# A change to a kernel

A Trainium2 kernel in raw Bass. Each change is traced through the code before it is run; then its result is given, and at the end why.

## The inputs

The reference program's inputs, by name, type and shape:

~~~text
x: float32 [6250, 128]
src: int32 [106250]
dst: int32 [106250]
edge_attr_3: float32 [106250, 3]
edge_attr_64: float32 [106250, 64]
edge_weight: float32 [106250]
L0_gnn_virt_h: float32 [1, 128]
L0_gnn_virt_edge_index: int32 [2, 1]
L0_gnn_Wq: float32 [128, 128]
L0_gnn_bq: float32 [128]
L0_gnn_Wk: float32 [128, 128]
L0_gnn_bk: float32 [128]
L0_gnn_Wv: float32 [128, 128]
L0_gnn_bv: float32 [128]
L1_gnn_W1n: float32 [128, 128]
L1_gnn_b1n: float32 [128]
L1_gnn_W2n: float32 [128, 128]
L1_gnn_b2n: float32 [128]
L1_gnn_W1e: float32 [64, 128]
L1_gnn_b1e: float32 [128]
L1_gnn_W2e: float32 [128, 128]
L1_gnn_b2e: float32 [128]
L1_gnn_gin_eps: float32 []
L1_gnn_rms_w: float32 [128]
L2_gnn_W_up0: float32 [32, 32]
L2_gnn_W_up1: float32 [32, 32]
L2_gnn_mlp_w0: float32 [8, 64]
L2_gnn_mlp_b0: float32 [64]
L2_gnn_mlp_w1: float32 [64, 64]
L2_gnn_mlp_b1: float32 [64]
L2_gnn_mlp_w2: float32 [64, 128]
L2_gnn_mlp_b2: float32 [128]
L2_gnn_W_out0: float32 [64, 32]
L2_gnn_W_out1: float32 [64, 32]
L3_gnn_W_src: float32 [128, 128]
L3_gnn_b_src: float32 [128]
L3_gnn_W_dst: float32 [128, 128]
L3_gnn_b_dst: float32 [128]
L3_gnn_W_v: float32 [128, 128]
L3_gnn_b_v: float32 [128]
~~~

## The kernel

This version passes the check below. Parts that the changes do not touch are left out, as marked.

~~~python
from contextlib import ExitStack
import concourse.bass as bass
from concourse import mybir
P = 128
N_NODES = 6250
N_EDGES = 106250
D = 128
BLOCK = 4
STREAMS = 4
X_TILES = 12
N_TILES = -(-N_NODES // P)
N_CHUNKS = -(-N_EDGES // P)
GROUP = 4
ROUND = 10
SPAN = 5
N_GROUPS = -(-(N_CHUNKS + N_TILES - 1) // (GROUP * ROUND)) * ROUND
N_ITEMS = GROUP * N_GROUPS
ITEM_TILES = -(-N_ITEMS // P)
ITEMS_PAD = ITEM_TILES * P
N_BLOCKS = -(-N_TILES // BLOCK)
LONG_ROUND, MSG_ROUND = 20, 16
LEAD0, LEAD2 = 7, 6
CHUNK_GROUPS = -(-N_CHUNKS // GROUP)
BEHIND = (N_TILES - 1 + GROUP - 1) // GROUP
# ... lines 25 to 28 left out
MUL, NB, RH = 32, 8, 64
SQ3 = 3.0 ** 0.5
AVG = 16.0
FAR = 1 << 20
STEP = 2.0 ** 106
# ... lines 34 to 37 left out
I32 = mybir.dt.int32
BF16 = mybir.dt.bfloat16
ALU = mybir.AluOpType
ACT = mybir.ActivationFunctionType
AX = mybir.AxisListType
DVE_ENGINE = mybir.EngineType.DVE
PE_ENGINE = mybir.EngineType.PE
# ... lines 45 to 50 stand in the diff
W2 = 256
W3 = 256
SIDE = 256
ACC_W = 3 * D
class Counter:
    def __init__(self, sem, by=1, base=0):
        self.sem, self.by, self.base, self.at, self.per, self.round = sem, by, base, 0, 0, 0
    def did(self, instruction):
        instruction.then_inc(self.sem, self.by)
        self.at += self.by
        return self, self.at
def wait(engine, *marks):
    last = {}
    for counter, at in marks:
        last[counter] = max(at, last.get(counter, 0))
    for counter, at in last.items():
        engine.wait_ge(counter.sem, counter.round * counter.per + (counter.base + at))
class Phase(ExitStack):
    def __init__(self, nc, tag, earlier):
        super().__init__()
        self.nc, self.tag, self.sems, self.earlier = nc, tag, [], earlier
    def sb(self, name, shape, dt=F32):
        return self.enter_context(self.nc.sbuf_tensor(f"{self.tag}_{name}", shape, dt))
    def sem(self, name):
        self.sems.append(self.nc.alloc_semaphore(f"{self.tag}_{name}"))
        return self.sems[-1]
    def end(self):
        self.earlier.extend(self.sems)
# ... lines 79 to 108 left out
def build(nc, a):
    PE, V, A, G, SP = nc.tensor, nc.vector, nc.scalar, nc.gpsimd, nc.sync
    ENGINES = (PE, V, A, G, SP)
    earlier, cleared = [], Counter(nc.alloc_semaphore("cleared"))
# ... lines 113 to 115 left out
    item_rows = dram("item_rows", [3, ITEMS_PAD], I32)
# ... lines 117 to 121 left out
    kv_t = dram("kv_t", [N_TILES * P, 2 * D])
    x1_t = dram("x1_t", [N_TILES * P, D + 1])
    up_t = dram("up_t", [N_TILES * P, D])
    fsv_t = dram("fsv_t", [N_TILES * P, 2 * D])
    def by_tile(table):
        return table.rearrange("(t p) d -> p t d", p=P)
    def carry(engine, sem):
        engine.sem_inc(sem, 1)
    def sb(ctx, name, shape, dt=F32):
        return ctx.enter_context(nc.sbuf_tensor(name, shape, dt))
    x = sb(root, "x", [P, N_TILES, D])
    acc = sb(root, "acc", [P, N_TILES, ACC_W])
    local = sb(root, "local", [P, ITEMS_PAD])
    src = sb(root, "src", [P, ITEMS_PAD + SPAN * GROUP], I32)
    inv_root_deg = sb(root, "inv_root_deg", [P, N_TILES])
    w_sdv, b_sdv = (sb(root, n, [P, 3 * D]) for n in ("w_sdv", "b_sdv"))
    src_c = sb(root, "src_c", [P, ITEM_TILES * P], I32)
    of_nodes = sb(root, "of_nodes", [P, 7, D])
    w2e, w1n, w2n, w_up, b2e, b2n, rms_w = (of_nodes[:, n, :] for n in range(7))
    w_out = sb(root, "w_out", [P, 2, D])
    b1n, eps1 = sb(root, "b1n", [P, 1]), sb(root, "eps1", [P, 1])
    ident = sb(root, "ident", [P, P])
    node_iota = sb(root, "node_iota", [P, P])
    ones_col = sb(root, "ones_col", [P, 1])
    tile_of = sb(root, "tile_of", [1, ITEMS_PAD], I32)
    node_step = sb(root, "node_step", [P, 1])
    banks = root.enter_context(nc.psum_tensor("banks", [P, 8, 512], F32))
    bank = [banks[:, i, :] for i in range(8)]
    def side(tiles):
        return acc[:, tiles, SIDE:SIDE + D]
    def vec_row(v):
        return v.rearrange("(a n) -> a n", a=1).to_broadcast([P, v.shape[0]])
    def vec_col(v):
# ... lines 155 to 162 stand in the diff
        d_head, d_out, d_rows, d_tile, d_ints, d_chunks = (
            dma(n) for n in ("d_head", "d_out", "d_rows", "d_tile", "d_ints", "d_chunks"))
        firsts = sb(ctx, "firsts", [P, ITEM_TILES, 2], I32)
        lasts = sb(ctx, "lasts", [P, ITEM_TILES, 1], I32)
        m = v.did(V.memset(firsts[:], 0))
        m = v.did(V.memset(lasts[:], 0))
        wait(SP, m)
        whole = N_CHUNKS // P
        rest = N_CHUNKS - whole * P
        with nc.allow_non_contiguous_dma(reason="a few destinations of each chunk"):
            for to, cols in ((firsts, slice(0, 2)), (lasts, slice(P, P + 1))):
                of = a["int_rows"][:, cols]
# ... lines 175 to 182 stand in the diff
        for n, name in enumerate(("k", "v", "q")):
            A.dma_start(w_qkv[:, n * D:(n + 1) * D], a[f"L0_gnn_W{name}"]).then_inc(loaded_qkv, 16)
            A.dma_start(b_qkv[:, n * D:(n + 1) * D], vec_row(a[f"L0_gnn_b{name}"])).then_inc(loaded_qkv, 16)
        iota_i = sb(ctx, "iota_i", [P, ITEMS_PAD], I32)
        item_i = sb(ctx, "item_i", [P, ITEM_TILES], I32)
        m1 = g.did(G.iota(iota_i[:], pattern=[[1, ITEMS_PAD]], base=0, channel_multiplier=0))
        m2 = g.did(G.iota(item_i[:], pattern=[[P, ITEM_TILES]], base=0, channel_multiplier=1))
        ones, above = sb(ctx, "ones", [P, P]), sb(ctx, "above", [P, P])
        g.did(G.memset(ident[:], 0.0))
        g.did(G.memset(ones_col[:], 1.0))
        m3 = g.did(G.memset(ones[:], 1.0))
# ... lines 194 to 199 stand in the diff
        iota = sb(ctx, "iota", [P, ITEMS_PAD])
        item_no = sb(ctx, "item_no", [P, ITEM_TILES])
        wait(V, m1, m2)
        m_iota = v.did(V.tensor_copy(iota[:], iota_i[:]))
        m = v.did(V.tensor_copy(item_no[:], item_i[:]))
        v.did(V.tensor_copy(node_iota[:], iota_i[:, 0:P]))
        wait(V, m)
        v.did(V.tensor_scalar(node_step[:], item_no[:, 0:1], STEP, None, ALU.mult))
        yield V, 1.5
        tiles_i = sb(ctx, "tiles_i", [P, 3, ITEM_TILES], I32)
# ... lines 210 to 218 left out
        m = v.did(V.tensor_scalar(upto[:], tiles[:, 2, :], float(N_TILES - 1), 1.0, ALU.min, ALU.add))
        ma = v.did(V.memset(found_by[:, :, 0:1], 1.0))
        mb = v.did(V.scalar_tensor_tensor(out=found_by[:, :, 1:2], in0=tiles[:, 1, :].unsqueeze(2), scalar=-1.0,
                                          in1=tiles[:, 0, :].unsqueeze(2), op0=ALU.add, op1=ALU.subtract))
        mc = v.did(V.tensor_scalar(padding[:], item_no[:], float(N_CHUNKS), float(FAR), ALU.is_ge, ALU.mult))
        wait(V, m)
        m = v.did(V.tensor_tensor(count[:], upto[:], tiles[:, 1, :], ALU.subtract))
# ... lines 226 to 230 left out
        m_upto = v.did(V.tensor_tensor(upto[:], upto[:], count[:], ALU.subtract))
# ... lines 232 to 235 left out
        before = sb(ctx, "before", [P, ITEM_TILES])
# ... lines 237 to 241 left out
        for k in range(ITEM_TILES):
            yield V, 0.6
            m = v.did(V.tensor_scalar(hit[:, k, :], iota[:], before[:, k:k + 1], None, ALU.is_ge))
        yield PE, 6.0
        wait(PE, m, ma, mb)
        for n in range(ITEM_TILES):
            for k in range(ITEM_TILES):
                m = PE.matmul(bank[7][:, 2 * n:2 * n + 2], hit[:, k, n * P:(n + 1) * P], found_by[:, k, :],
                              start=(k == 0), stop=(k == ITEM_TILES - 1))
# ... lines 251 to 259 stand in the diff
        wait(V, m)
# ... lines 261 to 327 stand in the diff
            yield A, 0.7
            wait(A, m)
            copied[n % 2] = act.did(A.activation((local, src)[k][:, lo * P:hi * P], to, ACT.Copy))
        yield A, 1.0
        wait(A, rows_in)
        m = act.did(A.activation(rows_f[:], rows_i[:], ACT.Copy))
        for n, lo in enumerate((0, 4)):
            hi = min(lo + 4, ITEM_TILES)
            to = bank[6 + n][:, 0:(hi - lo) * P]
            yield PE, 1.0
            wait(PE, m, copied[n])
            for q in range(lo, hi):
                mt = PE.transpose(to[:, (q - lo) * P:(q - lo + 1) * P], rows_f[:, q, :], ident[:])
# ... lines 341 to 343 left out
            copied[n] = act.did(A.activation(src_c[:, lo * P:hi * P], to, ACT.Copy))
        yield V, 1.2
        wait(V, m_near)
        m_reset = v.did(V.tensor_tensor(reset[:], near[:, :, 0:P], near[:, :, 1:], ALU.subtract))
        v.did(V.memset(src[:, ITEMS_PAD:], 0))
        yield SP, 0.9
# ... lines 350 to 355 stand in the diff
    class Stream:
        def __init__(self, ctx, number, n_streams):
            self.ctx, self.number = ctx, number
            self.pe, self.v, self.act, self.g = (Counter(ctx.sem(f"{n}{number}")) for n in ("pe", "v", "act", "g"))
            self.out = Counter(ctx.sem(f"out{number}"), 16)
            self.small = self.sb("small", [P, 5, BLOCK])
            self.stats = self.sb("stats", [P, BLOCK, 6])
            self.mean_var = self.sb("mean_var", [P, BLOCK, 2])
            self.n_banks = 2 if n_streams <= STREAMS else 1
            self.bank = [bank[self.n_banks * number + n % self.n_banks] for n in range(2)]
        def sb(self, name, shape, dt=F32):
            return self.ctx.sb(f"{name}{self.number}", shape, dt)
        def start(self, block):
            self.first = block * BLOCK
            self.size = min(BLOCK, N_TILES - self.first)
            self.own = slice(self.first, self.first + self.size)
# ... lines 372 to 374 left out
        def enter(self, engine):
            if engine not in self.entered:
                self.entered.append(engine)
                wait(engine, *self.last_block)
        def rows_are_out(self, engine):
            wait(engine, *self.last_out)
        def flat(self, n):
            return self.bank[n][:, 0:self.size * P]
        def wide(self, n):
            return self.flat(n).rearrange("p (t d) -> p t d", d=P)
        def transpose(self, of, to, n, ready=()):
            yield PE, 0.14 * self.size
            self.enter(PE)
            wait(PE, *ready)
            for j in range(self.size):
                m = PE.transpose(self.bank[n][:, j * P:(j + 1) * P], of(j), ident[:])
            m = self.pe.did(m)
            yield A, 0.6
            self.enter(A)
            wait(A, m)
            return self.act.did(A.activation(sliced(to, self), self.wide(n), ACT.Copy))
        def project(self, pairs, n, ready):
            yield PE, 0.25 * self.size * len(pairs)
            wait(PE, *ready)
# ... lines 399 to 403 left out
        def inverse_root(self, of, factor, eps, ready):
            col, root_of = (self.small[:, n, 0:self.size] for n in (0, 1))
            yield V, 0.15
            wait(V, *ready)
            m = self.v.did(V.tensor_scalar(col, of, factor, eps, ALU.mult, ALU.add))
            yield A, 0.25
            self.enter(A)
# ... lines 411 to 415 left out
        def layernorm(self, z, to, ready):
            yield V, 0.35 * self.size
            wait(V, *ready)
            for j in range(self.size):
                m = self.v.did(V.bn_stats(self.stats[:, j, :], z[:, j, :]))
            wait(V, m)
            for j in range(self.size):
                m = self.v.did(V.bn_aggr(self.mean_var[:, j, :], self.stats[:, j, :]))
            m = yield from self.inverse_root(self.mean_var[:, 0:self.size, 1], 1.0, LN_EPS, [m])
            wait(V, m)
            m = self.v.did(V.scalar_tensor_tensor(out=self.small[:, 4, 0:self.size], in0=self.mean_var[:, 0:self.size, 0],
                                                  scalar=-1.0, in1=self.small[:, 0, 0:self.size], op0=ALU.mult,
                                                  op1=ALU.mult))
            yield A, 0.4 * self.size
            self.rows_are_out(A)
            wait(A, m)
            for j in range(self.size):
                m = self.act.did(A.activation(to(j), z[:, j, :], ACT.Identity, scale=self.small[:, 0, j:j + 1],
                                              bias=self.small[:, 4, j:j + 1]))
            return m
        def project3(self, xt, ready, w, bias, first, rest):
            done = []
            for j in range(self.size):
                ps = self.bank[j % 2]
                yield PE, 0.7
                before = 2 * (j - self.n_banks)
                wait(PE, *(ready if before < 0 else done[before:before + 2]))
                m = self.pe.did(PE.matmul(ps[:, 0:3 * D], xt[:, j, :], w, start=True, stop=True))
                yield V, 0.7
                if j == 0:
                    self.enter(V)
                    self.rows_are_out(V)
                wait(V, m)
# ... lines 449 to 455 stand in the diff
                    k.start(b)
                    yield from steps()
            def age(s):
                return chained[s].first if chained[s] else -1
            streams = [Stream(ctx, s, n_streams) for s in range(n_streams)]
            chained = [None] * bool(also) + streams
            closing = []
            chains = ([also(ctx, closing)] if also else []) + [blocks(k, make(k)) for k in streams]
            upcoming = [next(chain) for chain in chains]
            chain_free, engine_free = [0.0] * bool(also) + [begin] * n_streams, {e: 0.0 for e in ENGINES}
            while any(upcoming):
                at, _, s = min((max(chain_free[s], engine_free[step[0]]), age(s), s)
                               for s, step in enumerate(upcoming) if step)
                engine, weight = upcoming[s]
# ... lines 470 to 475 stand in the diff
            for e in ENGINES:
                wait(e, *closing)
            ctx.end()
    def spread(col, width=D):
# ... lines 480 to 494 stand in the diff
                    PE.wait_ge(made_ident, 1)
                    PE.wait_ge(loaded_qkv, 96)
                for n in range(k.first // X_TILES, (k.first + k.size - 1) // X_TILES + 1):
                    PE.wait_ge(loaded_x[n], 16)
# ... lines 499 to 513 stand in the diff
            zs = k.sb("zs", [P, 2, BLOCK, HEADS0])
            def by_head(t):
                return t.rearrange("p t (h c) -> p t h c", h=HEADS0)
            def steps():
                deg, inv = k.small[:, 2, 0:k.size], inv_root_deg[:, k.own]
                yield V, 0.6
                k.enter(V)
                m = k.v.did(V.tensor_scalar(zs[:, 0, 0:k.size], acc[:, k.own, D:D + HEADS0], 1e-6, None, ALU.add))
                mb = k.v.did(V.tensor_scalar(deg, acc[:, k.own, D + HEADS0], 1.0, None, ALU.max))
                wait(V, m)
                m = k.v.did(V.reciprocal(zs[:, 1, 0:k.size], zs[:, 0, 0:k.size]))
                yield A, 0.25
                k.enter(A)
                wait(A, mb)
                ma = k.act.did(A.activation(k.small[:, 3, 0:k.size], deg, ACT.Sqrt))
                yield V, 0.7
                wait(V, m)
                m = k.v.did(V.tensor_tensor(by_head(sliced(z, k)), by_head(acc[:, k.own, 0:D]),
                                            zs[:, 1, 0:k.size].unsqueeze(3).to_broadcast([P, k.size, HEADS0, HDIM0]),
                                            ALU.mult))
                yield G, 1.4
                k.enter(G)
                wait(G, m)
                m = k.g.did(G.tensor_tensor(sliced(z, k), sliced(z, k), x[:, k.own, :], ALU.add))
                yield V, 0.4
                k.rows_are_out(V)
                wait(V, ma)
                mr = k.v.did(V.reciprocal(inv, k.small[:, 3, 0:k.size]))
                wait(V, mr)
                k.v.did(V.tensor_copy(t1[:, 0:k.size, 0:1], inv.unsqueeze(2)))
                m = yield from k.layernorm(z, lambda j: x[:, k.first + j, :], [m])
                yield G, 1.4
                k.rows_are_out(G)
                wait(G, m)
                m = k.g.did(G.tensor_tensor(t1[:, 0:k.size, 1:], x[:, k.own, :], tiles_of(b2e[:], k.size), ALU.add))
                yield A, 0.4 * k.size
                wait(A, m, mr)
                for j in range(k.size):
                    m = k.act.did(A.activation(t1[:, j, 1:], t1[:, j, 1:], ACT.Copy,
                                               scale=inv_root_deg[:, k.first + j:k.first + j + 1]))
                yield SP, 0.4
                wait(SP, m, (k.v, k.v.at))
                k.out.did(SP.dma_start(by_tile(x1_t)[:, k.own, :], sliced(t1, k)))
            return steps
        node_phase("after0", make, 7)
    def after1():
        def make(k):
            h, ht, z, xb, sq = (k.sb(n, [P, BLOCK, D]) for n in ("h", "ht", "z", "xb", "sq"))
            t2 = k.sb("t2", [P, BLOCK, D])
            def steps():
# ... lines 564 to 569 left out
                ready = yield from k.transpose(lambda j: acc[:, k.first + j, D:W1], ht, 0)
# ... lines 571 to 580 left out
                ready = yield from k.transpose(lambda j: h[:, j, :], ht, 0, [m])
                yield PE, 1.0
                wait(PE, ready)
# ... lines 584 to 587 left out
                m = k.act.did(A.activation(sliced(h, k).rearrange("p t d -> p (t d)"), k.flat(1), ACT.Relu,
                                           bias=b1n[:]))
# ... lines 590 to 609 left out
                ready = yield from k.transpose(lambda j: x[:, k.first + j, :], ht, 1, [m])
# ... lines 611 to 620 left out
    def after2():
        def make(k):
            ht, ht2, z = (k.sb(n, [P, BLOCK, D]) for n in ("ht", "ht2", "z"))
            t3 = k.sb("t3", [P, BLOCK, 2 * D])
            def steps():
# ... lines 626 to 637 left out
                ready = yield from k.transpose(lambda j: x[:, k.first + j, :], ht, 1, [m])
                done = yield from k.project3(ht, [ready], w_sdv[:], b_sdv, lambda j: t3[:, j, :],
                                             lambda j: side(k.first + j))
                yield SP, 0.4
                wait(SP, *done)
# ... lines 643 to 645 left out
    def after3():
# ... lines 647 to 649 left out
        def inverses(ctx, closing):
            make = counters(ctx)
# ... lines 652 to 657 left out
            ready = [act.did(A.activation(side(own), acc[:, own, 0:D], ACT.Ln, bias=tiny[:])) for own in blocks]
# ... lines 659 to 663 left out
        def make(k):
# ... lines 665 to 700 left out
    class EdgePass:
        def __init__(self, ctx, table, width, sums, slots=ROUND, fixed=(), sels=SPAN, own=0, turns=2, cleared=False,
                     source=src, half=SPAN, groups=N_GROUPS, reuse=ROUND, sel=None,
                     rows=None):
            self.ctx, self.sb, self.sem, self.table, self.sums = ctx, ctx.sb, ctx.sem, table, sums
# ... lines 706 to 717 left out
            self.s_rows = [self.sem(f"rows{u}") for u in range(slots)]
# ... lines 719 to 724 left out
            for to, of in fixed:
                SP.dma_start(to, of).then_inc(self.s_load, 16)
            self.loads = 16 * len(fixed)
            self.cleared = cleared
            if not cleared:
                V.memset(acc[:, :, 0:sums], 0.0).then_inc(self.zeroed, 1)
            if fixed:
                for e in (PE, V, A):
                    e.wait_ge(self.s_load, self.loads)
# ... lines 734 to 744 left out
        def gather(self, g, s_free, s_ahead=None, lead=0):
# ... lines 746 to 758 left out
            for i in range(GROUP):
                at = (g.u % self.per_round) * GROUP + i
                index = self.index[:, at:at + 1] if from_ring else self.source[:, g.n * GROUP + i:g.n * GROUP + i + 1]
                G.indirect_dma_start(out=self.rows[:, u, i, 0:self.width], out_offset=None, in_=self.table,
                                     in_offset=bass.IndirectOffsetOnAxis(ap=index, axis=0)
# ... lines 764 to 768 left out
        def have_rows(self, engine, g):
            engine.wait_ge(self.s_rows[g.at(self.slots)], (g.turn(self.slots) + 1) * 64)
# ... lines 771 to 779 left out
        def selector(self, in_place=False):
            away = None if in_place else self.sb("away", [P, GROUP, P])
            s_away = self.sem("away")
            def distance(g):
# ... lines 784 to 788 left out
                to = self.place_of_sel(g) if in_place else away
                for i in range(GROUP):
                    m = A.activation(to[:, i, :], node_iota[:], ACT.Abs,
                                     bias=local[:, ds(g.n * GROUP + i, 1)], scale=-1.0)
# ... lines 793 to 814 left out
        def add(self, i, s_scaled=None):
            def stage(g):
# ... lines 817 to 827 left out
                elif not self.cleared:
                    V.wait_ge(self.zeroed, 1)
                to = acc[:, ds(self.tiles_to[i], 1), 0:self.sums]
                V.tensor_tensor(to, to, bank[n_bank][:, col:col + self.sums].unsqueeze(1), ALU.add
                                ).then_inc(self.s_added[i], 1)
            return stage
        def tiles(self, g, engine):
            _, tiles = nc.values_load_multi_w_load_instructions(
                tile_of[0:1, ds(g.n * GROUP, GROUP)], engines=(engine,), min_val=0, max_val=N_TILES - 1,
                skip_runtime_bounds_check_because=CLIPPED)
            return tiles
        def run(self, stages, stored=()):
            pipeline(nc, stages, self.per_round, self.rounds)
            self.ctx.clear_earlier()
            cleared.did(G.drain())
            for e in ENGINES:
# ... lines 844 to 846 left out
                e.wait_ge(cleared.sem, cleared.at)
                e.wait_ge(self.s_added[GROUP - 1], N_GROUPS)
                carry(e, self.s_carry)
            self.ctx.end()
    def quad(b, width=P):
        return bank[b][:, 0:GROUP * width].rearrange("p (i d) -> p i d", i=GROUP)
    def of_chunks(stage):
# ... lines 854 to 860 stand in the diff
            clip = ps.sb("clip", [P, 2, GROUP * HEADS0])
            msg = ps.sb("msg", [P, SPAN, GROUP, W0])
            s_q, s_prod, s_dots, s_clip, s_score, s_msg, ones = (
                ps.sem(n) for n in ("q", "prod", "dots", "clip", "score", "msg", "ones"))
            near = ps.sb("near", [P, SPAN, GROUP, P + 1])
            apart, sel_t = ps.sb("apart", [P, GROUP, P]), ps.sb("sel_t", [P, 2, GROUP, P])
            minus_node = ps.sb("minus_node", [P, 1])
            s_near, s_kept = [ps.sem(f"near{u}") for u in range(SPAN)], [ps.sem(f"kept{u}") for u in range(2)]
            s_t, s_apart, ready = (ps.sem(n) for n in ("t", "apart", "ready"))
            distance, at_zero = ps.selector()
            V.tensor_scalar(minus_node[:], node_step[:], -1.0 / STEP, None, ALU.mult).then_inc(ready, 1)
            A.wait_ge(ready, 1)
            V.memset(msg[:, :, :, W0 - 1], 1.0).then_inc(ones, 1)
            PE.wait_ge(ones, 1)
            def gather(g):
# ... lines 876 to 878 left out
                SP.dma_start(near[:, g.at(SPAN)].rearrange("p i e -> p (i e)"),
                             near_d[ds(g.n, 1), :].to_broadcast([P, GROUP * (P + 1)])).then_inc(s_near[g.at(SPAN)], 16)
            def turn(g):
# ... lines 882 to 884 left out
                A.activation(apart[:], near[:, g.at(SPAN), :, 1:], ACT.Abs, bias=minus_node[:], scale=1.0 / STEP
# ... lines 886 to 890 left out
                A.activation(sel_t[:, g.r2], apart[:], ACT.Relu, bias=ones_col[:], scale=-1.0).then_inc(s_t, 1)
# ... lines 892 to 895 left out
            def queries_to_edges(g):
# ... lines 897 to 900 left out
                for i in range(GROUP):
                    m = PE.matmul(bank[B_Q[g.r2]][:, i * P:(i + 1) * P], sel_t[:, g.r2, i, :],
                                  side(ds(tiles[i], 1)).rearrange("p a d -> p (a d)"),
                                  start=True, stop=True)
                m.then_inc(s_q, 1)
            def products(g):
# ... lines 907 to 910 left out
                V.tensor_tensor(prod[:], ps.row(g)[:, :, 0:D], quad(B_Q[g.r2]), ALU.mult
# ... lines 912 to 918 left out
            def score(g):
# ... lines 920 to 926 left out
                of = clip[:, g.r2, :].rearrange("p (i h) -> p i h", i=GROUP)
                A.activation(msg[:, g.at(SPAN), :, D:D + HEADS0], of, ACT.Exp, scale=0.25)
                if g.old(2):
                    A.wait_ge(s_msg, g.upto(-2))
                A.activation(scores(g), of, ACT.Exp, scale=0.25).then_inc(s_score, 1)
            def scores(g):
                return bank[B_S[g.r2]][:, 0:GROUP * HEADS0].rearrange("p (i h) -> p i h", i=GROUP)
            def message(g):
                V.wait_ge(s_score, g.upto(0))
                V.tensor_tensor(msg[:, g.at(SPAN), :, 0:D].rearrange("p i (h c) -> p i h c", c=HDIM0),
                                ps.row(g)[:, :, D:2 * D].rearrange("p i (h c) -> p i h c", c=HDIM0),
                                scores(g).unsqueeze(3).to_broadcast([P, GROUP, HEADS0, HDIM0]),
                                ALU.mult).then_inc(s_msg, 1)
            def sums(g):
                PE.wait_ge(s_msg, g.upto(0))
# ... lines 942 to 950 stand in the diff
            loads += [(w_up[MUL + c:P:3, MUL + MUL * c:2 * MUL + MUL * c], a["L2_gnn_W_up1"]) for c in range(3)]
# ... lines 952 to 961 stand in the diff
                    return
                V.wait_ge(s_w, 16 * len(loads))
                V.tensor_scalar(w_up[:], w_up[:], MUL ** -0.5, None, ALU.mult).then_inc(s_made, 1)
                V.tensor_scalar(eps1[:], eps1[:], 1.0, None, ALU.add).then_inc(s_made, 1)
                scale = (2 * MUL) ** -0.5 / AVG
                V.tensor_scalar(w_out[0:2 * MUL, 0, 0:MUL], raw[0:2 * MUL, 0, :], scale, None, ALU.mult).then_inc(s_made, 1)
                for c, (lo, half) in enumerate(((2 * MUL, 0), (0, 1), (2 * MUL, 1))):
                    for row, factor in ((lo, scale * SQ3), (lo + MUL, scale)):
                        V.tensor_scalar(w_out[row:row + MUL, half, MUL + c:P:3], raw[row:row + MUL, half, :], factor,
                                        None, ALU.mult).then_inc(s_made, 1)
            ps.run([(0, gather), (2, queries_to_edges), (5, sums), (6, ps.add(0)), (4, message),
                    (6, ps.add(1)), (3, products), (6, ps.add(2)), (3, dot), (6, ps.add(3)), (3, score),
                    (2, keep), (1, turn), (3, distance), (3, at_zero), (0, load_weights), (0, make_weights)],
                   [(s_w, 16 * len(loads)), (s_made, 9), *((sem, N_GROUPS // 2 * 16) for sem in s_kept)])
    def edges1():
        with Phase(nc, "e1", earlier) as ctx:
            w1 = ctx.sb("w1", [ED + 1, D])
            slot_of = ctx.sb("slot", [1, ITEMS_PAD], I32)
            ATTRS = 4
            sel = side(slice(0, 8)).rearrange("p (s i) e -> p s i e", i=GROUP)
            attr = side(slice(8, 24))[0:ED + 1].rearrange("p (s i) e -> p s i e", i=GROUP)
            floats, squares, emb = side(slice(24, 28)), side(slice(28, 31)), side(slice(31, 39))
            norm, clipped, inside = (acc[:, t, SIDE:SIDE + D] for t in (39, 40, 41))
            ps = EdgePass(ctx, x1_t, D + 1, W1, own=D, sels=2, sel=sel, slots=LONG_ROUND, source=src_c, half=LONG_ROUND // 2,
                          groups=CHUNK_GROUPS, reuse=LONG_ROUND - BEHIND, fixed=
                          [(w1[0:ED, :], a["L1_gnn_W1e"]),
                           (w1[ED:ED + 1, :], a["L1_gnn_b1e"].rearrange("(a n) -> a n", a=1)),
                           (slot_of[:], item_rows[1:2, :])])
            SP.wait_ge(ps.s_load, ps.loads)
# ... lines 991 to 1017 left out
            def weighted(g):
                A.wait_ge(s_h, g.upto(0))
                ps.have_rows(A, g)
                for i in range(GROUP):
                    m = A.activation(ps.row(g)[:, i, D + 1:], bank[B_H[g.r2]][:, i * P:(i + 1) * P], ACT.Relu,
                                     scale=ps.row(g)[:, i, 0:1])
                m.then_inc(s_relu, 1)
            def sums(g):
                _, slots = nc.values_load_multi_w_load_instructions(
# ... lines 1027 to 1038 left out
            def radial(g):
# ... lines 1040 to 1055 left out
                for j in range(NB):
                    me = act.did(A.activation(emb[:, j, :], clipped, ACT.Square, scale=float(1 - NB),
                                              bias=node_iota[:, j:j + 1]))
# ... lines 1059 to 1090 left out
    def edges2():
        with Phase(nc, "e2", earlier) as ctx:
# ... lines 1093 to 1144 left out
            def silu1(g):
# ... lines 1146 to 1148 left out
                A.activation(h1[:, g.r2, :], hidden_bank(g, 0), ACT.Silu, bias=b0[:]).then_inc(s_silu1, 1)
# ... lines 1150 to 1154 left out
            def silu2(g):
# ... lines 1156 to 1158 left out
                for h in range(2):
                    units = slice(h * RH, (h + 1) * RH)
                    m = A.activation(h2[0:RH, g.r2, h * 2 * P:(h + 1) * 2 * P], hidden_bank(g, 1)[units, :], ACT.Silu,
                                     bias=b1[units, :])
# ... lines 1163 to 1181 left out
            def by_direction(g):
# ... lines 1183 to 1185 left out
                V.tensor_tensor(u_c, vectors(g), direction(g), ALU.mult).then_inc(s_u_c, 1)
# ... lines 1187 to 1212 left out
            def sums(g):
                _, slots = nc.values_load_multi_w_load_instructions(
# ... lines 1215 to 1225 left out
    def edges3():
        with Phase(nc, "e3", earlier) as ctx:
# ... lines 1228 to 1245 left out
            s_rise, s_shrink, s_gap, s_first, s_f, s_scaled, start, s_heads, spread_heads = (
                ps.sem(n) for n in ("rise", "shrink", "gap", "first", "f", "scaled", "start", "heads", "spread_heads"))
# ... lines 1248 to 1251 left out
            V.tensor_scalar(minus[:], ident[:], -1.0, None, ALU.mult).then_inc(start, 1)
# ... lines 1253 to 1261 left out
            V.tensor_scalar(firsts[:], bank[B_F][:, 0:N_GROUPS], 1.0 / STEP, None, ALU.mult).then_inc(start, 1)
# ... lines 1263 to 1295 left out
            def take(g):
# ... lines 1297 to 1299 left out
                A.activation(logit[:, g.at(SPAN), :], bank[B_A[g.r2]], ACT.Copy).then_inc(s_taken, 1)
            def leaky(g):
                V.wait_ge(s_taken, g.upto(0))
                V.scalar_tensor_tensor(out=logit[:, g.at(SPAN), :], in0=bank[B_A[g.r2]], scalar=0.2,
                                       in1=logit[:, g.at(SPAN), :], op0=ALU.mult, op1=ALU.max).then_inc(s_l, 1)
# ... lines 1305 to 1326 left out
            def shrinks(g):
# ... lines 1328 to 1330 left out
                A.activation(rise[:], top_before(g), ACT.Relu, bias=top[:, g.at(SPAN), 0:1], scale=-1.0).then_inc(s_rise, 1)
# ... lines 1332 to 1334 left out
                A.activation(shrink[:, g.r2:g.r2 + 1], rise[:], ACT.Exp, scale=-1.0).then_inc(s_shrink, 1)
# ... lines 1336 to 1344 left out
            def factors(g):
# ... lines 1346 to 1348 left out
                PE.transpose(bank[B_F][:, 0:D], at_first[:, g.r2, :], ident[:]).then_inc(s_f, 1)
            def scaled(g):
# ... lines 1351 to 1354 left out
                to = acc[:, ds(ps.tiles_to[0], 1), 0:W3].rearrange("p a (k d) -> p (a k) d", k=2)
# ... lines 1356 to 1373 left out
            def message(g):
                V.wait_ge(s_exp, g.upto(0))
                values = ps.row(g)[:, :, D:2 * D]
                V.tensor_tensor(values, values, quad(B_D[g.r2]), ALU.mult).then_inc(s_msg, 1)
# ... lines 1378 to 1403 left out
def kernel(**inputs):
# ... lines 1405 to 1413 left out
    dst = get("dst")
# ... lines 1415 to 1435 left out
~~~

## The check

Each version is built for the chip and then run in the instruction-level simulator with its race detector on. The run must end, and the outputs must be finite and agree with the reference within bounds. A version can fail by a data race, a semaphore race, a deadlock, NaN or inf, wrong values, a read of memory that it has not written, or a refusal by the build. The simulator fills memory that was never written with NaN and refuses most reads of bytes that still belong to an earlier tile.

## Change 1, to the kernel above

~~~diff
--- before.py
+++ after.py
@@ -45,6 +45,7 @@
 SP_ENGINE = mybir.EngineType.SP
 ds = bass.ds
 HAND_OVER = 0.15
+TO_INT = 1.5 * 2.0 ** 23
 CLIPPED = "the setup clips tiles and chunks to their tables"
 W0 = 128 + HEADS0 + 1
 W1 = 2 * D
@@ -155,8 +156,8 @@
         return v.rearrange("(n a) -> n a", a=1)
     def counters(ctx):
         return lambda name, by=1: Counter(ctx.sem(name), by)
-    def tables(ctx, closing, loaded_x, loaded_qkv, made_ident, cleared_x, first_weights):
-        w_qkv, b_qkv = first_weights
+    own_made, w_qkv, b_qkv = [], w_sdv, b_sdv
+    def tables(ctx, closing, loaded_x, loaded_qkv, made_ident, cleared_x):
         make = counters(ctx)
         pe, v, act, g = make("pe"), make("v"), make("act"), make("g")
         dma = lambda name: make(name, 16)
@@ -175,8 +176,8 @@
                 d_head.did(SP.dma_start(to[:, 0:whole, :], of[0:whole * P, :].rearrange("(q p) k -> p q k", p=P)))
                 heads_in = d_head.did(SP.dma_start(to[0:rest, whole, :], of[whole * P:N_CHUNKS, :]))
         for lo, sem in zip(range(0, FULL_TILES, X_TILES), loaded_x):
-            SP.dma_start(x[:, lo:lo + X_TILES, :],
-                         a["x"][lo * P:(lo + X_TILES) * P, :].rearrange("(t p) d -> p t d", p=P)).then_inc(sem, 16)
+            (SP if lo else A).dma_start(x[:, lo:lo + X_TILES, :], a["x"][lo * P:(lo + X_TILES) * P, :]
+                                        .rearrange("(t p) d -> p t d", p=P)).then_inc(sem, 16)
         G.memset(x[:, FULL_TILES:, :], 0.0).then_inc(cleared_x, 1)
         SP.wait_ge(cleared_x, 1)
         SP.dma_start(x[0:REST, FULL_TILES, :], a["x"][FULL_TILES * P:N_NODES, :]).then_inc(loaded_x[-1], 16)
@@ -194,6 +195,7 @@
         wait(G, m3)
         G.affine_select(out=ident[:], in_=ident[:], compare_op=ALU.not_equal, fill=1.0,
                         base=0, pattern=[[-1, P]], channel_multiplier=1).then_inc(made_ident, 1)
+        g.did(G.memset(acc[:, :, 0:W0], 0.0))
         m_above = g.did(G.affine_select(out=above[:], in_=ones[:], compare_op=ALU.is_gt, fill=0.0,
                                         base=0, pattern=[[1, P]], channel_multiplier=-1))
         cleared = [g.did(G.memset(to[:], 0.0)) for to in (w_up, w_out)]
@@ -251,9 +253,11 @@
         m = pe.did(m)
         found = sb(ctx, "found", [P, ITEM_TILES, 2])
         chunk, tile = (sb(ctx, n, [P, ITEM_TILES]) for n in ("chunk", "tile"))
-        item_tab = sb(ctx, "item_tab", [P, 4, ITEM_TILES], I32)
+        chunk_i = sb(ctx, "chunk_i", [P, ITEM_TILES], I32)
+        row_tab = sb(ctx, "row_tab", [P, 3, ITEM_TILES])
+        row_i = sb(ctx, "row_i", [3 * ITEM_TILES, P], I32)
         wraps = sb(ctx, "wraps", [P, 2, ITEM_TILES])
-        tile_base = sb(ctx, "tile_base", [P, ITEM_TILES])
+        tile_base, near_base = (sb(ctx, n, [P, ITEM_TILES]) for n in ("tile_base", "near_base"))
         yield V, 1.0
         wait(V, m)
         m = v.did(V.tensor_copy(found[:].rearrange("p q k -> p (q k)"), bank[7][:, 0:2 * ITEM_TILES]))
@@ -261,67 +265,68 @@
         ma = v.did(V.tensor_scalar(chunk[:], found[:, :, 0], -1.0, None, ALU.add))
         mb = v.did(V.tensor_tensor(tile[:], found[:, :, 1], item_no[:], ALU.add))
         wait(V, ma, mb)
-        v.did(V.tensor_copy(item_tab[:, 1, :], chunk[:]))
-        v.did(V.tensor_scalar(item_tab[:, 0, :], tile[:], float(N_TILES - 1), None, ALU.min))
-        m_tab = v.did(V.tensor_scalar(tile_base[:], tile[:], float(P), None, ALU.mult))
-        m = v.did(V.memset(wraps[:], 0.0))
-        wait(V, m)
+        m_chunk = v.did(V.tensor_copy(chunk_i[:], chunk[:]))
+        v.did(V.tensor_scalar(row_tab[:, 0, :], tile[:], float(N_TILES - 1), None, ALU.min))
+        v.did(V.tensor_scalar(tile_base[:], tile[:], -float(P), None, ALU.mult))
+        m_bases = v.did(V.tensor_scalar(near_base[:], tile[:], -float(P) * STEP, None, ALU.mult))
         for n, slots in enumerate((LONG_ROUND * GROUP, MSG_ROUND * GROUP)):
-            for wrap in range(slots, N_CHUNKS, slots):
-                m = v.did(V.scalar_tensor_tensor(out=wraps[:, n], in0=chunk[:], scalar=float(wrap), in1=wraps[:, n],
-                                                 op0=ALU.is_ge, op1=ALU.add))
-                wait(V, m)
-            m_slots = v.did(V.scalar_tensor_tensor(out=item_tab[:, 2 + n, :], in0=wraps[:, n], scalar=float(-slots),
-                                                   in1=chunk[:], op0=ALU.mult, op1=ALU.add))
+            m = v.did(V.tensor_scalar(wraps[:, n], chunk[:], 1.0 / slots, 0.5 / slots - 0.5, ALU.mult, ALU.add))
+            wait(V, m)
+            m = v.did(V.tensor_scalar(wraps[:, n], wraps[:, n], TO_INT, None, ALU.add))
+            wait(V, m)
+            m = v.did(V.tensor_scalar(wraps[:, n], wraps[:, n], TO_INT, None, ALU.subtract))
+            wait(V, m)
+            m_rows = v.did(V.scalar_tensor_tensor(out=row_tab[:, 1 + n, :], in0=wraps[:, n], scalar=float(-slots),
+                                                  in1=chunk[:], op0=ALU.mult, op1=ALU.add))
         ints = sb(ctx, "ints", [P, ITEM_TILES, 2 * P + 2], I32)
         rows_i, rows_f = (sb(ctx, n, [P, ITEM_TILES, P], t) for n, t in (("rows_i", I32), ("rows_f", F32)))
         m = g.did(G.memset(rows_i[:], 0))
         yield G, 9.0
-        wait(G, m_tab)
+        wait(G, m_chunk)
         for q in range(ITEM_TILES):
             ints_in = d_ints.did(G.indirect_dma_start(
                 out=ints[:, q, :], out_offset=None, in_=a["int_rows"],
-                in_offset=bass.IndirectOffsetOnAxis(ap=item_tab[:, 1, q:q + 1], axis=0)))
+                in_offset=bass.IndirectOffsetOnAxis(ap=chunk_i[:, q:q + 1], axis=0)))
         yield SP, 0.8
         wait(SP, m)
         d_chunks.did(SP.dma_start(rows_i[:, 0:N_CHUNKS // P, :], a["int_rows"][0:N_CHUNKS // P * P, P + 2:]
                                 .rearrange("(q p) e -> p q e", p=P)))
         rows_in = d_chunks.did(SP.dma_start(rows_i[0:N_CHUNKS % P, N_CHUNKS // P, :],
                                           a["int_rows"][N_CHUNKS // P * P:N_CHUNKS, P + 2:]))
-        yield SP, 5.0
-        wait(SP, m_tab, m_slots)
-        with nc.allow_non_contiguous_dma(reason="a small table, once"):
-            d_tile.did(SP.dma_start(item_rows[0, :].rearrange("(q p) -> p q", p=P), item_tab[:, 0, :]))
-            for n in (1, 2):
-                m = d_tile.did(SP.dma_start(item_rows[n, :].rearrange("(q p) -> p q", p=P), item_tab[:, 1 + n, :]))
-        wait(SP, m)
-        tile_in = d_rows.did(SP.dma_start(tile_of[:], item_rows[0:1, :]))
-        dst = sb(ctx, "dst", [P, ITEM_TILES, P + 2])
+        yield PE, 0.3
+        wait(PE, m_rows)
+        m = pe.did(PE.transpose(bank[6][0:3 * ITEM_TILES, 0:P], row_tab[:].rearrange("p n q -> p (n q)"), ident[:]))
+        yield A, 0.3
+        wait(A, m)
+        m_row = act.did(A.activation(row_i[:], bank[6][0:3 * ITEM_TILES, 0:P], ACT.Copy))
+        yield SP, 0.5
+        wait(SP, m_row)
+        rows_out = d_tile.did(SP.dma_start(item_rows.rearrange("n (q p) -> (n q) p", p=P), row_i[:]))
         by_item = sb(ctx, "by_item", [P, 2, ITEM_TILES, P])
         near = sb(ctx, "near", [P, ITEM_TILES, P + 1])
         reset = sb(ctx, "reset", [P, ITEM_TILES, P], BF16)
-        yield V, 2.2
-        wait(V, ints_in)
-        mb = v.did(V.tensor_copy(dst[:], ints[:, :, 0:P + 2]))
-        ms = v.did(V.tensor_copy(by_item[:, 1], ints[:, :, P + 2:]))
-        yield V, 2.8
-        wait(V, mb)
+        yield A, 1.0
+        wait(A, ints_in)
+        ms = act.did(A.activation(by_item[:, 1], ints[:, :, P + 2:], ACT.Copy))
+        yield A, 2.6
+        wait(A, m_bases)
         for q in range(ITEM_TILES):
-            m_near = v.did(V.tensor_scalar(near[:, q, :], dst[:, q, 0:P + 1], tile_base[:, q:q + 1], STEP,
-                                           ALU.subtract, ALU.mult))
-            m = v.did(V.tensor_scalar(by_item[:, 0, q, :], dst[:, q, 1:P + 1], tile_base[:, q:q + 1], None,
-                                      ALU.subtract))
-        m_items = m
+            m_items = act.did(A.activation(by_item[:, 0, q, :], ints[:, q, 1:P + 1], ACT.Identity,
+                                           bias=tile_base[:, q:q + 1]))
+        yield A, 2.6
+        for q in range(ITEM_TILES):
+            m_near = act.did(A.activation(near[:, q, :], ints[:, q, 0:P + 1], ACT.Identity,
+                                          bias=near_base[:, q:q + 1], scale=STEP))
         yield SP, 0.5
         wait(SP, m_near)
         d_out.did(SP.dma_start(near_d.rearrange("g (i e) -> (g i) e", i=GROUP)
                                .rearrange("(q p) e -> p q e", p=P), near[:]))
-        copied = [None, None]
+        copied = [m_row, m_row]
         for n, (k, lo) in enumerate(((1, 0), (0, 0), (1, 4), (0, 4))):
             hi = min(lo + 4, ITEM_TILES)
             to = bank[6 + n % 2][:, 0:(hi - lo) * P]
             yield PE, 1.0
-            wait(PE, m_items, ms, *([copied[n % 2]] if n >= 2 else []))
+            wait(PE, m_items, ms, copied[n % 2])
             for q in range(lo, hi):
                 m = PE.transpose(to[:, (q - lo) * P:(q - lo + 1) * P], by_item[:, k, q, :], ident[:])
             m = pe.did(m)
@@ -350,6 +355,9 @@
         wait(SP, m_reset)
         d_out.did(SP.dma_start(reset_d.rearrange("g (i e) -> (g i) e", i=GROUP)
                                .rearrange("(q p) e -> p q e", p=P), reset[:]))
+        yield SP, 0.3
+        wait(SP, rows_out)
+        tile_in = d_rows.did(SP.dma_start(tile_of[:], item_rows[0:1, :]))
         closing += [(d_out, d_out.at), tile_in, *cleared, *copied]
     def sliced(t, k):
         return t[:, 0:k.size]
@@ -449,7 +457,25 @@
                 done.append(self.v.did(V.tensor_tensor(first(j), ps[:, 0:2 * D], bias[:, 0:2 * D], ALU.add)))
                 done.append(self.v.did(V.tensor_tensor(rest(j), ps[:, 2 * D:3 * D], bias[:, 2 * D:3 * D], ALU.add)))
             return done
-    def node_phase(tag, make, n_streams=STREAMS, also=None, begin=0.0):
+        def project2(self, xt, ready, w, bias, to):
+            done = []
+            for j in range(0, self.size, 2):
+                n = min(2, self.size - j)
+                ps = self.bank[1 - j // 2 % 2]
+                yield PE, 0.45 * n
+                wait(PE, *ready)
+                for k in range(n):
+                    m = PE.matmul(ps[:, k * 2 * D:(k + 1) * 2 * D], xt(j + k), w, start=True, stop=True)
+                m = self.pe.did(m)
+                yield V, 0.35 * n
+                if j == 0:
+                    self.enter(V)
+                    self.rows_are_out(V)
+                wait(V, m)
+                done.append(self.v.did(V.tensor_tensor(to[:, j:j + n, :], ps[:, 0:n * 2 * D].rearrange("p (t d) -> p t d", t=n),
+                                                       tiles_of(bias, n), ALU.add)))
+            return done
+    def node_phase(tag, make, n_streams=STREAMS, also=None, begin=0.0, late=None):
         with Phase(nc, tag, earlier) as ctx:
             def blocks(k, steps):
                 for b in range(k.number, N_BLOCKS, n_streams):
@@ -470,6 +496,10 @@
                 engine_free[engine] = at + weight
                 chain_free[s] = at + weight + HAND_OVER
                 upcoming[s] = next(chains[s], None)
+            if late:
+                for e in (PE, V):
+                    wait(e, *[(c, c.at) for k in streams for c in (k.pe, k.v, k.act)])
+                late(ctx)
             for k in streams:
                 for e in ENGINES:
                     wait(e, *[(c, c.at) for c in (k.pe, k.v, k.act, k.g, k.out) if c.at])
@@ -480,15 +510,28 @@
         return col.unsqueeze(2).to_broadcast([P, col.shape[1], width])
     def tiles_of(row, n):
         return row.unsqueeze(1).to_broadcast([P, n, row.shape[1]])
+    def project_own(ctx, w, bias):
+        pe, v = Counter(ctx.sem("pe_own")), Counter(ctx.sem("v_own"))
+        done = []
+        for b in range(N_BLOCKS):
+            own = slice(b * BLOCK, min((b + 1) * BLOCK, N_TILES))
+            n = own.stop - own.start
+            to = bank[b % 6][:, 0:n * P]
+            if b >= 6:
+                wait(PE, done[b - 6])
+            for j in range(n):
+                m = PE.matmul(to[:, j * P:(j + 1) * P], side(own.start + j), w, start=True, stop=True)
+            m = pe.did(m)
+            wait(V, m)
+            done.append(v.did(V.tensor_tensor(side(own), to.rearrange("p (t d) -> p t d", t=n), tiles_of(bias, n), ALU.add)))
+        wait(PE, done[-1])
+        return done[-1]
     def project0():
         loaded_x = [nc.alloc_semaphore(f"loaded_x{n}") for n in range(FULL_TILES // X_TILES + 1)]
         loaded_qkv, made_ident, cleared_x = (nc.alloc_semaphore(n) for n in ("loaded_qkv", "made_ident", "cleared_x"))
         first_weights = []
         def make(k):
-            xt, kv = k.sb("xt", [P, BLOCK, D]), k.sb("kv", [P, BLOCK, 2 * D])
-            if not first_weights:
-                first_weights.extend(k.sb(n, [P, 3 * D]) for n in ("w_qkv", "b_qkv"))
-            w_qkv, b_qkv = first_weights
+            kv = k.sb("kv", [P, BLOCK, 2 * D])
             def steps():
                 yield PE, 0.1
                 if k.first == 0:
@@ -499,15 +542,14 @@
                 if k.first == 0:
                     yield V, 0.1
                     V.wait_ge(loaded_qkv, 96)
-                ready = yield from k.transpose(lambda j: x[:, k.first + j, :], xt, 0)
-                done = yield from k.project3(xt, [ready], w_qkv[:], b_qkv, lambda j: kv[:, j, :],
-                                             lambda j: side(k.first + j))
+                ready = yield from k.transpose(lambda j: x[:, k.first + j, :], side(k.own), 0)
+                done = yield from k.project2(lambda j: side(k.first + j), [ready], w_qkv[:, 0:2 * D], b_qkv[:, 0:2 * D], kv)
                 yield SP, 0.4
                 wait(SP, *done)
                 k.out.did(SP.dma_start(by_tile(kv_t)[:, k.own, :], sliced(kv, k)))
             return steps
-        node_phase("proj0", make, 3, lambda ctx, closing: tables(ctx, closing, loaded_x, loaded_qkv, made_ident, cleared_x,
-                                                        first_weights), 10.0)
+        node_phase("proj0", make, 3, lambda ctx, closing: tables(ctx, closing, loaded_x, loaded_qkv, made_ident, cleared_x),
+                   6.0, lambda ctx: own_made.append(project_own(ctx, w_qkv[:, 2 * D:], b_qkv[:, 2 * D:])))
     def after0():
         def make(k):
             z, t1 = k.sb("z", [P, BLOCK, D]), k.sb("t1", [P, BLOCK, D + 1])
@@ -854,7 +896,7 @@
         return lambda g: None if isinstance(g.n, int) and g.n >= CHUNK_GROUPS else stage(g)
     def edges0():
         with Phase(nc, "e0", earlier) as ctx:
-            ps = EdgePass(ctx, kv_t, 2 * D, W0)
+            ps = EdgePass(ctx, kv_t, 2 * D, W0, cleared=True)
             B_Q, B_S = (4, 5), (6, 7)
             prod = ps.sb("prod", [P, GROUP, D])
             dots = ps.sb("dots", [P, GROUP * HEADS0])
@@ -942,9 +984,9 @@
                 PE.wait_ge(ps.s_sel, g.upto(0))
                 ps.scatter(g, lambda i: [(0, msg[:, g.at(SPAN), i, :])])
             raw = ps.sb("raw", [P, 2, MUL])
-            loads = [(w_sdv[:, n * D:(n + 1) * D], a[f"W_{name}_t"]) for n, name in enumerate(("src", "v", "dst"))]
-            loads += [(b_sdv[:, n * D:(n + 1) * D], vec_row(a[f"L3_gnn_b_{name}"])) for n, name in enumerate(("src", "v", "dst"))]
-            loads += [(w2e[:], a["L1_gnn_W2e"]), (w1n[:], a["L1_gnn_W1n"]), (w2n[:], a["L1_gnn_W2n"]),
+            later = [(w_sdv[:, n * D:(n + 1) * D], a[f"W_{name}_t"]) for n, name in enumerate(("src", "v", "dst"))]
+            later += [(b_sdv[:, n * D:(n + 1) * D], vec_row(a[f"L3_gnn_b_{name}"])) for n, name in enumerate(("src", "v", "dst"))]
+            loads = [(w2e[:], a["L1_gnn_W2e"]), (w1n[:], a["L1_gnn_W1n"]), (w2n[:], a["L1_gnn_W2n"]),
                       (b2e[:], vec_row(a["L1_gnn_b2e"])), (b2n[:], vec_row(a["L1_gnn_b2n"])),
                       (rms_w[:], vec_row(a["L1_gnn_rms_w"])), (b1n[:], vec_col(a["L1_gnn_b1n"])),
                       (eps1[:], a["gin_eps"].to_broadcast([P, 1])), (w_up[0:MUL, 0:MUL], a["L2_gnn_W_up0"])]
@@ -952,10 +994,14 @@
             loads += [(raw[rows, half, :], a[f"L2_gnn_W_{of}"]) for rows, half, of in (
                 (slice(0, 2 * MUL), 0, "out0"), (slice(2 * MUL, P), 0, "out1"),
                 (slice(0, 2 * MUL), 1, "out1"), (slice(2 * MUL, P), 1, "out1"))]
+            first_later = len(loads)
+            loads += later
             s_w, s_made = ps.sem("w"), ps.sem("made")
             def load_weights(g):
                 if isinstance(g.n, int):
-                    for to, of in loads[2 * g.n:2 * g.n + 2]:
+                    for n, (to, of) in enumerate(loads[2 * g.n:2 * g.n + 2], 2 * g.n):
+                        if n == first_later:
+                            wait(SP, own_made[0])
                         SP.dma_start(to, of).then_inc(s_w, 16)
             def make_weights(g):
                 if not isinstance(g.n, int) or g.n != ROUND + 2:
~~~

### Trace

1. The hunks, in order.
 - `TO_INT` is added.
 - `own_made` is added, and `w_qkv`/`b_qkv` become the root tensors `w_sdv`/`b_sdv`.
 - The x load for `lo == 0` moves to A's queue.
 - G clears `acc[:, :, 0:W0]`.
 - `item_tab` is replaced by `chunk_i`, `row_tab`, `row_i`, and `near_base` is new.
 - Wrap counting becomes rounding. Item rows go through a PE transpose in bank 6, and A replaces V for `by_item` and `near`. `copied` starts at `m_row`.
 - The `tile_of` load moves to the end of `tables`.
 - `project2`, `late` and `project_own` are new. `project0` writes transposed x into `side`, and `begin` becomes 6.0.
 - edges0 gets `cleared=True`, and its `w_sdv`/`b_sdv` loads go last, behind a wait on SP.

2. Sizes: N_TILES = 49, N_CHUNKS = 831, N_GROUPS = 220, ITEM_TILES = 7, ITEMS_PAD = 896, N_BLOCKS = 13. `row_tab` flattens to 21 columns. SBUF loses `xt`, `dst` and two weight buffers and gains small tables, so space closes.

3. The x load on A still increments `loaded_x[0]` by 16, and PE waits for 16 on it. The destination is a root tensor with no earlier user in that range. The remainder still waits for `cleared_x` on SP. Closed.

4. Who orders G's clear of `acc[:, :, 0:W0]` before edges0's adds? It is a `g.did` in front of `cleared = [g.did(G.memset(to[:], 0.0)) ...]`, on the same counter. `closing` holds `*cleared`, and every engine runs `wait(e, *closing)`. Reaching the later count needs the earlier increment, so V sees zeros. W0 is 128 + HEADS0 + 1, while A writes from column 256, so bytes are disjoint. With `cleared=True`, the printed branch `elif not self.cleared` skips the `zeroed` wait that would otherwise hang.

5. Does the rounding equal floor(chunk/slots)? With slots = 80, chunk 0 gives -0.49375, rounded to 0. Chunk 79 gives 0.49375, so 0. Chunk 80 gives 0.50625, so 1. Chunk 830 gives 830.5/80 - 0.5 = 9.881, so 10, and 830 - 800 = 30. For 64, chunk 63 gives 0.492 and chunk 64 gives 0.508. The margin of at least 0.006 dwarfs fp32 error. Adding 1.5·2^23 leaves one-unit spacing, and the sum is stored before subtraction. V waits follow each dependent step. Values are right.

6. The row path: `PE.transpose(bank[6][0:21, 0:P], ...)` follows `wait(PE, m_rows)`, the last V write of `row_tab`; rows 0 and 1 precede it on V's counter. Output row n·7+q, column p is item q·128+p, matching `"n (q p) -> (n q) p"`. A copies PSUM to I32 `row_i`, and SP waits `m_row`. Streams use banks 0–5 (n_banks = 2, three streams), so bank 6 is private to `tables`.

7. Is `ident` made before that transpose on PE? Stream 0 emits `PE.wait_ge(made_ident, 1)` at planned time 6.0 or once PE is free. The table's transpose comes after weights 1.5, 7 × 0.6, PE 6.0, V 1.0, G 9.0 and SP 0.8, so it is emitted later on PE. Closed by queue order.

8. `copied = [m_row, m_row]` with the unconditional `copied[n % 2]` guards bank 6 against the row copy. Bank 7 was read by V into `found`. `m_items` follows A's wait on `m_bases`, later on V than that read. Later turns wait for the copy two turns before.

9. A's new arithmetic: `by_item[:, 0]` is ints + (-128·tile), the old difference. `near` is ints·2^106 + (-128·tile·2^106). Both terms are integers times a power of two. Even FAR = 2^20 gives 2^126, and a tile near 896 gives below 2^123, so nothing overflows. The Trainium skill (ScalarE page) gives scale and bias as one fused multiply-add in fp32; separate roundings would also be exact here. A waits `ints_in` (the seventh gather) and then `m_bases`, which covers `tile_base` too. `m_near` is now a mark of `act`, and SP and V wait on it unchanged.

10. Removed waits: `m_tab` guarded chunk indices, and G now waits `m_chunk`. `rows_out` precedes `tile_in` through `wait(SP, rows_out)`, and `tile_in` stays in `closing`, so later SP reads of `item_rows` are ordered.

11. `project2`, block of 4: j = 0 uses bank n = 1 and j = 2 uses n = 0. Bank 0 was read by A in `transpose`, and `wait(PE, *ready)` names that read. Each fills 2 × 256 = 512 fp32, one bank. The second matmul's start flag clears bits only, and neither half accumulates. In the last block of 1, n = 1. Reuse from the previous block rests on `enter(PE)`, whose `last_block` is left out; the printed use waits on it before the transpose. V calls `enter` and `rows_are_out` before overwriting `kv`.

12. `project_own`: `late` first makes PE and V wait for all streams' pe, v and act, so transposed x in `side` is complete and banks 0–5 are read out. b = 0 uses bank 0, b = 5 bank 5; b = 6 waits `done[0]`; b = 12 has one tile in bank 0 after `done[6]`. V overwrites `side(own)` only after the block's last matmul. The Trainium skill (TensorE page) says matmuls complete in program order, so the mark covers all four reads. `wait(PE, done[-1])` protects edges0's query reads and its first bank writes.

13. Could edges0's reload of `w_sdv` overtake readers? Loads number 9 + 3 + 4 = 16, then 6. At g.n = 8, n = 16 equals `first_later`, and SP waits for `v_own` at 13. Those V additions follow the last PE reads of the query weights. The key and value readers are covered by the end-of-phase waits on every engine. All 22 loads are issued by g.n = 10, before `make_weights` at 12. Issuers V and PE never wait on SP inside `project_own`, so no cycle forms.

14. Can `clear_earlier` clear `v_own` under SP's wait? Its body is left out. The printed chain is SP wait, loads, `s_w`, V's `wait_ge(s_w, 352)` at group 12, V's later messages, and `stored` also names `s_w`. This orders the wait before the end of the pass.

15. The riskiest access is the in-place reuse of `side` and the `w_sdv` overwrite. Both close, through `late`'s waits and `wait(SP, own_made[0])`. The residue is unseen lines and the builder. The forecast is a pass.

Verdict before the run: it passes the check (chance of passing: 84 in 100).

### Result

The version passed the check.

## Why change 1 passed

A near version failed with a data race:

~~~text
PsumBankConflict: PSUM bank conflict (core 0): PE WRITE(banks) and the earlier Activation READ(banks) both use PSUM bank 6, partitions 0-31, and nothing orders them: the earlier instruction is Activation instruction #42 and engine PE is only synchronized with Activation instructions through #41.
Prior Instruction I-606 : ACT Activation wait:S[proj0_pe]>=8 out=[dt.int32@src_c_set:[[896, 128], [1, 512]]] in=[dt.float32@banks_set+3072:[[4096, 128], [1, 512]], 0, 1, 0] func=ActivationFunctionType.Copy  update:S[proj0_act]++1
[cut]
~~~

From that version to this one (the hunks that bear on the fault; 6 others are left out):

~~~diff
--- before.py
+++ after.py
@@ -517,7 +517,7 @@
             own = slice(b * BLOCK, min((b + 1) * BLOCK, N_TILES))
             n = own.stop - own.start
-            to = bank[b % 8][:, 0:n * P]
-            if b >= 8:
-                wait(PE, done[b - 8])
+            to = bank[b % 6][:, 0:n * P]
+            if b >= 6:
+                wait(PE, done[b - 6])
             for j in range(n):
                 m = PE.matmul(to[:, j * P:(j + 1) * P], side(own.start + j), w, start=True, stop=True)
~~~

The easiest place to break was the PSUM handover at the end of `proj0`. `project_own` runs from `late`, while `tables` may still be copying transposes out of banks 6 and 7 on A. Before it, PE and V wait only on `[(c, c.at) for k in streams for c in (k.pe, k.v, k.act)]`, which leaves out the `act` counter of `tables`; `wait(e, *closing)` with `*copied` comes after `late`.

The line that keeps it right is `to = bank[b % 6][:, 0:n * P]`: with three streams of two banks each, banks 0 to 5 belong to the streams, and their counters are waited for.

The near version had `bank[b % 8]`, so b = 6 wrote bank 6. Its message names that pair: a PE write to bank 6 and I-606, the `ACT.Copy` into `src_c`, with PE synchronized only through Activation instruction #41, one short of #42. The rule is in the message and in the PSUM skill page: two engines on one bank and quadrant must be ordered.

Other hunks of change 1 let `w_sdv` carry the first weights, and its reload stands behind `wait(SP, own_made[0])`; no run shows that wait missing.

On a chip. No chip run of this version is shown, and a pass in the simulator leaves that open.

The trace in hindsight. The forecast was right. Step 12 decided it, with step 6's remark that streams use banks 0–5 and bank 6 is private to `tables`; it checked b = 6 and b = 12 but did not say that `late` runs before the `closing` waits. Recounted: 13 blocks, 16 loads before `later`, 22 in all, first later load at group 8, last at group 10, `make_weights` at 12 and 352 on `s_w` agree. Step 9's bound holds: "a tile near 896" times 128 times 2^106 is about 2^122.8, below 2^123 as said. Steps 11 and 14 rested on left-out lines (`last_block`, `clear_earlier`); the pass settles both for the checker, and also step 13's reload order.

To carry over. When work is added at the end of a phase, list which chains its waits cover, and check that every PSUM bank it writes belongs only to those chains; a chain whose completion is awaited later may still be reading its banks.
